# A change to a kernel

A Trainium2 kernel in Tile for eight cores. Each change is traced through the code before it is run; then its result is given, and at the end why.

## The inputs

From the reference program:

~~~python
kernel_name = 'mk_sandwich_d1_jaxref_r2_320b6b'
~~~

The reference program's inputs, by name, type and shape, before any split over the cores:

~~~text
L0_attn_x: bfloat16 [8, 1024, 512]
L0_attn_Wq: bfloat16 [512, 512]
L0_attn_bq: bfloat16 [512]
L0_attn_Wk: bfloat16 [512, 512]
L0_attn_bk: bfloat16 [512]
L0_attn_Wv: bfloat16 [512, 512]
L0_attn_bv: bfloat16 [512]
L0_attn_Wo: bfloat16 [512, 512]
L0_attn_bo: bfloat16 [512]
L0_ffn_weight: bfloat16 [512, 512]
~~~

## The kernel

This version passes the check below.

~~~python
import ml_dtypes
import numpy as np
import concourse.bass as bass
import concourse.tile as tile
from concourse import mybir
from concourse.libnrt import (
    PhysicalAddress,
    get_dma_mask_from_physical,
    logical_to_physical_core_id,
)
DT = mybir.dt
A = mybir.AluOpType
AF = mybir.ActivationFunctionType
AX = mybir.AxisListType
F32, BF, FP = DT.float32, DT.bfloat16, DT.float16
D, T, NT, NH = 512, 1024, 8, 16
EPS = 1e-5
QS = float(1.0 / np.sqrt(32.0))
MAGIC = 1536.0
def input_shard_spec():
    return {"L0_attn_x": (("core_a", "core_b", "hbm"), None, None)}
def _hadamard():
    h = np.array([[1.0]])
    while h.shape[0] < D // 2:
        h = np.block([[h, h], [h, -h]])
    return h
def _bf_consts():
    ident = np.eye(128)
    had = _hadamard().reshape(2, 128, 256).transpose(1, 0, 2).reshape(128, D)
    sel = np.zeros((128, 128))
    sel[0:2, :] = 1.0
    p, q = np.arange(128)[:, None], np.arange(64)[None, :]
    m = np.where(p >= 64, (p - 64 <= q), True).astype(np.float64)
    return np.concatenate([ident, sel] + [m] * 8 + [had], axis=1).astype(ml_dtypes.bfloat16)
def _f_consts():
    p = np.arange(128, dtype=np.float64)
    c = np.zeros((128, 8), np.float32)
    c[:, 0] = p - 96
    c[:, 2] = EPS
    c[:, 3] = -MAGIC
    c[:, 4] = np.log(1e-5 * np.sqrt(512.0))
    c[:, 5] = MAGIC
    return c
class Sched:
    ENG = "PADG"
    def __init__(self, rings):
        self.free = {e: 0.0 for e in self.ENG}
        self.mode = ""
        self.rings = rings
        self.rel = {t: [] for t in rings}
        self.ev = {}
        self.live = []
        self.n = 0
        self.busy = {}
        self.log = []
    def add(self, gen, prio=None):
        self.n += 1
        self.live.append([gen, next(gen), self.n if prio is None else prio])
    def _cand(self, r, prio):
        rdy = r["rdy"]
        for n in r["need"]:
            if n not in self.ev:
                return None
            rdy = max(rdy, self.ev[n])
        for t in set(r["alloc"]):
            n = r["alloc"].count(t)
            held = sum(q is None for q in self.rel[t])
            done = sorted(q for q in self.rel[t] if q is not None)
            k = len(done) - (self.rings[t] - held - n)
            if k > len(done):
                return None
            if k > 0:
                rdy = max(rdy, done[k - 1])
        best = None
        for e, c in r["eng"].items():
            if e == "P" and r["mode"] != self.mode:
                c += 0.11
            st = max(rdy, self.free[e])
            if best is None or st + c < best[2]:
                best = (st, (e == "P" and r["mode"] != self.mode, prio), st + c, e)
        return best
    def run(self, until=None):
        while self.live:
            best = None
            for it in self.live:
                c = self._cand(it[1], it[2])
                if c and (best is None or c[:2] < best[0][:2]):
                    best = (c, it)
            assert best, [(it[2], it[1]) for it in self.live]
            (st, _, end, e), it = best
            r = it[1]
            self.free[e] = end
            self.busy[e] = self.busy.get(e, 0.0) + end - st
            self.log.append((st, end, e, it[0].__name__, it[2]))
            if e == "P":
                self.mode = r["mode"]
            hs = []
            for t in r["alloc"]:
                self.rel[t].append(None)
                hs.append((t, len(self.rel[t]) - 1))
            for t, k in r["free"]:
                self.rel[t][k] = end + LAT
            for n in r["sets"]:
                self.ev[n] = end + LAT
            try:
                it[1] = it[0].send((e, end + LAT, hs))
            except StopIteration:
                self.live.remove(it)
LAT = 0.15
def R(eng, cost=None, rdy=0.0, need=(), alloc=(), free=(), mode="f", sets=()):
    return dict(
        eng=eng if isinstance(eng, dict) else {eng: cost},
        rdy=rdy, need=list(need), alloc=list(alloc), free=list(free), mode=mode, sets=list(sets),
    )
def kernel(tc: tile.TileContext, ins: dict, outs: list) -> None:
    nc = tc.nc
    v, g_, a, pe, sp = nc.vector, nc.gpsimd, nc.scalar, nc.tensor, nc.sync
    out = outs[0]
    x = ins["L0_attn_x"][0].rearrange("(t p) d -> p t d", p=128)
    cb = nc.inline_tensor(_bf_consts(), name="cbf")
    cf = nc.inline_tensor(_f_consts(), name="cf32")
    with (
        tc.tile_pool(name="w", bufs=1) as w,
        tc.tile_pool(name="k", bufs=3) as k,
        tc.tile_pool(name="pss", bufs=2, space=bass.MemoryType.PSUM) as pss,
        tc.tile_pool(name="psm", bufs=4, space=bass.MemoryType.PSUM) as psm,
    ):
        def ps(shape, dt=F32, name="m"):
            return psm.tile(shape, dt, name=name, tag="m")
        recv = [w.tile([128, 7, D], BF, name=f"recv{t}") for t in range(NT)]
        with tc.collective(
            replica_groups=[list(range(8))], shared_outs=[r[:] for r in recv], sems=NT
        ) as cc:
            a.preload_act_table_set("natural_log_exp_and_others")
            cbt = w.tile([128, 256 + 512 + D], BF, name="cbt")
            cft = w.tile([128, 8], F32, name="cft")
            xs = [w.tile([128, 2, D], BF, name=f"x{i}", tag="xr", bufs=4) for i in range(4)]
            W = {n: k.tile([128, 4, D], BF, name="W" + n, tag="Wn", bufs=4) for n in "qkvof"}
            dram = {n: ins[f] for n, f in dict(q="L0_attn_Wq", k="L0_attn_Wk", v="L0_attn_Wv", o="L0_attn_Wo", f="L0_ffn_weight").items()}
            bcol = {n: w.tile([128, 4], BF, name="b" + n) for n in "qkv"}
            bo0 = w.tile([128, D], BF, name="bo0")
            def wload(n, eng):
                eng.dma_start(out=W[n][:], in_=dram[n].rearrange("(a p) i -> p a i", p=128))
            sp.dma_start(out=xs[0][:], in_=x[:, 0:2, :])
            a.dma_start(out=cbt[:, 0:256], in_=cb[:, 0:256])
            wload("q", sp)
            sp.dma_start(out=xs[1][:], in_=x[:, 2:4, :])
            a.dma_start(out=cft[:], in_=cf[:, :])
            for n in "qkv":
                a.dma_start(out=bcol[n][:], in_=ins["L0_attn_b" + n].rearrange("(c p) -> p c", p=128))
            wload("k", sp)
            wload("v", sp)
            sp.dma_start(out=xs[2][:], in_=x[:, 4:6, :])
            sp.dma_start(out=xs[3][:], in_=x[:, 6:8, :])
            sp.dma_start(out=cbt[:, 256:], in_=cb[:, 256:])
            wload("o", sp)
            wload("f", sp)
            g_.memset(bo0[:], 0.0)
            sp.dma_start(out=bo0[0:1, :], in_=ins["L0_attn_bo"][None, :])
            S = Sched(dict(m=4, s=2, T=5, T3=6, P=3))
            for n, t in dict(x0=3.2, Wq=4.9, x1=5.7, Wk=7.5, Wv=9.1, x2=10.0, x3=10.8, msk=11.3, Wo=12.9, Wf=14.6).items():
                S.ev[n] = t
            S.free = dict(P=2.0, A=2.0, D=2.0, G=2.0)
            identb = cbt[:, 0:128]
            sel = cbt[:, 128:256]
            msk = cbt[:, 256:768]
            had = cbt[:, 768:].rearrange("p (c d) -> p c d", c=2)
            identh = w.tile([128, 128], FP, name="identh")
            v.tensor_copy(identh[:], identb)
            bD, _, cEps, cNM, cLF, cM = (cft[:, i : i + 1] for i in range(6))
            def evac(e, out, in_):
                if e == "A":
                    a.copy(out, in_)
                else:
                    v.tensor_copy(out, in_)
            def evac_bias(e, out, in_, bias, scale=1.0):
                if e == "A":
                    a.activation(out, in_, AF.Identity, bias=bias, scale=scale)
                elif scale == 1.0:
                    v.tensor_scalar(out, in_, bias, None, A.add)
                else:
                    v.tensor_scalar(out, in_, scale, bias, A.mult, A.add)
            WT = {n: w.tile([128, 4, D], BF if n in "qkvf" else FP, name="WT" + n) for n in "qkvof"}
            def wprep(n):
                for c2 in range(2):
                    _, t, (m,) = yield R("P", 0.62, need=["W" + n], alloc="m")
                    p_ = ps([128, 2, D], BF, name="wtp")
                    for j in range(2):
                        for o in range(4):
                            pe.transpose(p_[:, j, o * 128 : o * 128 + 128], W[n][:, o, (2 * c2 + j) * 128 : (2 * c2 + j) * 128 + 128], identb)
                    e, t, _ = yield R(dict(A=0.9, D=0.6), rdy=t, free=[m], sets=[f"WT{n}{c2}"])
                    evac(e, WT[n][:, 2 * c2 : 2 * c2 + 2, :], p_[:])
            negc = w.tile([128, 2], BF, name="negc")
            g_.memset(negc[:], -1.0 / D)
            def center(n, src, need):
                t = 0.0
                sm = k.tile([128, D], FP, name="sm", tag="sm", bufs=2)
                for o in range(3):
                    _, t, _ = yield R("G", 1.15, rdy=t, need=need)
                    g_.tensor_tensor(sm[:], sm[:] if o else src[:, 0, :], src[:, o + 1, :], A.add)
                _, t, (m,) = yield R("P", 0.3, rdy=t, alloc="m")
                pm = ps([128, 4, 2])
                for c in range(4):
                    pe.matmul(pm[:, c, :], sm[:, c * 128 : c * 128 + 128], negc[:], start=True, stop=True)
                mu = k.tile([128, 4, 2], F32, name="mu", bufs=2)
                _, tm, _ = yield R("D", 0.13, rdy=t, free=[m])
                v.tensor_copy(mu[:], pm[:])
                for c in range(4):
                    _, t, (m,) = yield R("P", 0.33, alloc="m")
                    p_ = ps([128, D], BF, name="wop")
                    for o in range(4):
                        pe.transpose(p_[:, o * 128 : o * 128 + 128], src[:, o, c * 128 : c * 128 + 128], identb)
                    e, t, _ = yield R(dict(A=0.48, D=0.34), rdy=max(t, tm), free=[m], sets=[f"WT{n}{c}"])
                    evac_bias(e, WT[n][:, c, :], p_[:], mu[:, c, 0:1])
            mv = w.tile([128, NT, 2], F32, name="mv1")
            lnv = w.tile([128, NT], F32, name="lnv")
            r1 = w.tile([128, NT], F32, name="r1")
            sgx = w.tile([128, NT], F32, name="sgx")
            e1 = w.tile([128, NT], F32, name="e1")
            xn = w.tile([128, NT, D], FP, name="xn")
            xT = [w.tile([128, 4, 512], FP, name=f"xT{h}") for h in range(2)]
            def ln1(i):
                sl = slice(2 * i, 2 * i + 2)
                _, t, _ = yield R("D", 1.4, need=[f"x{i}"])
                for t_ in (2 * i, 2 * i + 1):
                    st = k.tile([128, 6], F32, name="st1")
                    v.bn_stats(st[:], xs[i][:, t_ % 2, :])
                    v.bn_aggr(mv[:, t_, :], st[:])
                _, t, _ = yield R("A", 0.35, rdy=t)
                a.activation(lnv[:, sl], mv[:, sl, 1], AF.Ln, bias=cEps)
                a.activation(r1[:, sl], lnv[:, sl], AF.Exp, scale=-0.5)
                _, t, _ = yield R("D", 0.66, rdy=t)
                for t_ in (2 * i, 2 * i + 1):
                    v.tensor_scalar(xn[:, t_, :], xs[i][:, t_ % 2, :], mv[:, t_, 0:1], r1[:, t_ : t_ + 1], A.subtract, A.mult)
                _, t, (m,) = yield R("P", 0.62, rdy=t, alloc="m")
                p_ = ps([128, 2, 4, 128], FP, name="xtp")
                for j in range(2):
                    for c in range(4):
                        pe.transpose(p_[:, j, c, :], xn[:, 2 * i + j, c * 128 : c * 128 + 128], identh[:])
                e, t, _ = yield R(dict(A=0.9, D=0.6), rdy=t, free=[m], sets=[f"xT{i}"])
                dst = xT[i // 2][:, :, (i % 2) * 256 : (i % 2) * 256 + 256].rearrange("p c (j t) -> p j c t", j=2)
                evac(e, dst, p_[:])
                yield R("A", 0.19, rdy=t, sets=[f"sgx{i}"])
                a.activation(sgx[:, sl], lnv[:, sl], AF.Exp, scale=0.5)
                yield R("G", 0.32, rdy=t, sets=[f"e1{i}"])
                g_.tensor_tensor(e1[:, sl], r1[:, sl], r1[:, sl], A.mult)
                g_.tensor_scalar(e1[:, sl], e1[:, sl], EPS, None, A.mult)
            bqs = w.tile([128, 4], F32, name="bqs")
            bkf = w.tile([128, 4], F32, name="bkf")
            QT = [[w.tile([128, 512], FP, name=f"QT{g}{h}") for h in range(2)] for g in range(4)]
            KT = [[w.tile([128, 576], FP, name=f"KT{g}{h}") for h in range(2)] for g in range(4)]
            V1 = [w.tile([128, NH, 33], FP, name=f"V1{t}") for t in range(NT)]
            V2 = [w.tile([128, NH, 33], FP, name=f"V2{t}") for t in range(NT)]
            for t in range(NT):
                g_.memset(V1[t][:, :, 32:33], 1.0)
            g_.memset(V2[0][0:64, :, :], 0.0)
            for g in range(4):
                g_.memset(KT[g][0][:, 0:64], 0.0)
            g_.tensor_copy(bkf[:], bcol["k"][:])
            g_.tensor_scalar(bqs[:], bcol["q"][:], QS, None, A.mult)
            def qk(g, h):
                xn_ = [f"xT{2 * h}", f"xT{2 * h + 1}"]
                _, t, (m, m2) = yield R("P", 1.06, need=xn_ + ["WTq0", "WTq1"], alloc="mm")
                q_ = ps([128, 512])
                for c in range(4):
                    pe.matmul(q_[:], WT["q"][:, c, g * 128 : g * 128 + 128], xT[h][:, c, :], start=c == 0, stop=c == 3)
                tq = t
                _, t, _ = yield R("P", 1.06, need=["WTk0", "WTk1"])
                k_ = ps([128, 512])
                for c in range(4):
                    pe.matmul(k_[:], WT["k"][:, c, g * 128 : g * 128 + 128], xT[h][:, c, :], start=c == 0, stop=c == 3)
                e, _, _ = yield R(dict(A=0.48, D=0.66), rdy=tq, free=[m], sets=[f"Q{g}{h}"])
                evac_bias(e, QT[g][h][:], q_[:], bqs[:, g : g + 1], QS)
                need = [f"K{g}0"] if h else []
                e, t, _ = yield R(dict(A=0.48, D=0.66), rdy=t, need=need, free=[m2], sets=[] if h else [f"K{g}{h}"])
                evac_bias(e, KT[g][h][:, 64:], k_[:], bkf[:, g : g + 1])
                if h == 1:
                    _, t, _ = yield R("G", 0.2, rdy=t, sets=[f"K{g}{h}"])
                    g_.tensor_copy(KT[g][1][:, 0:64], KT[g][0][:, 512:576])
            def vproj(t):
                _, t_, (m,) = yield R("P", 1.06, need=[f"xT{t // 2}", "WTv0", "WTv1"], alloc="m")
                p_ = ps([128, 512])
                for c in range(4):
                    pe.matmul(p_[:], xT[t // 4][:, c, (t % 4) * 128 : (t % 4) * 128 + 128], WT["v"][:, c, :], start=c == 0, stop=c == 3)
                e, t_, _ = yield R(dict(A=0.48, D=0.66), rdy=t_, free=[m])
                evac(e, V1[t][:, :, 0:32], p_[:].rearrange("p (h d) -> p h d", h=NH))
                S.ev[f"V{t}"] = t_ + 2.6
                sp.dma_start(out=V2[t][64:128, :, :], in_=V1[t][0:64, :, :])
                if t + 1 < NT:
                    sp.dma_start(out=V2[t + 1][0:64, :, :], in_=V1[t][64:128, :, :])
            On = [w.tile([128, 4, D], FP, name=f"On{h}") for h in range(2)]
            def att(g, h, pr, extra=()):
                _, t, (sb, pb) = yield R("P", 0.42, need=[f"Q{g}{h}", f"K{g}{h}", *extra], alloc=["s", "P"], mode="r")
                P = k.tile([128, 2, 8, 64], BF, name="P", bufs=3)
                s = pss.tile([128, 2, 8, 64], F32, name="s")
                for qb in range(8):
                    for i in range(2):
                        r = slice(32 * (2 * pr + i), 32 * (2 * pr + i) + 32)
                        pe.matmul(s[:, i, qb, :], KT[g][h][r, qb * 64 : qb * 64 + 128], QT[g][h][r, qb * 64 : qb * 64 + 64], start=True, stop=True)
                _, t, _ = yield R("A", 0.95, rdy=t, free=[sb])
                a.activation(P[:], s[:], AF.Exp, bias=bD)
                e, t, _ = yield R(dict(D=0.62, G=2.2), rdy=t, need=["msk"])
                Pf = P[:].rearrange("p i m q -> p i (m q)")
                (v if e == "D" else g_).tensor_tensor(Pf, Pf, msk.unsqueeze(1).broadcast_to([128, 2, 512]), A.mult)
                _, t, (m,) = yield R("P", 0.6, rdy=t, need=[f"V{4 * h + j}" for j in range(4)], alloc="m", free=[pb], mode="c")
                o = ps([128, 4, 2, 33])
                for qb in range(8):
                    for i in range(2):
                        hd = 4 * g + 2 * pr + i
                        vv = V1 if qb % 2 else V2
                        e = qb % 2
                        pe.matmul(o[64 * e : 64 * e + 64, qb // 2, i, :], P[:, i, qb, :], vv[4 * h + qb // 2][:, hd, :], start=True, stop=True)
                _, t, _ = yield R("D", 0.45, rdy=t, free=[m], sets=[f"O{g}{h}{pr}"])
                rd = k.tile([128, 4, 2], F32, name="rd")
                v.reciprocal(rd[:], o[:, :, :, 32])
                h0 = (4 * g + 2 * pr) * 32
                dst = On[h][:, :, h0 : h0 + 64].rearrange("p t (i d) -> p t i d", i=2)
                v.tensor_tensor(dst, o[:, :, :, 0:32], rd[:].unsqueeze(3).broadcast_to([128, 4, 2, 32]), A.mult)
            brow = w.tile([128, D], FP, name="brow")
            def bias_row():
                bvb = k.tile([128, 4, 128], BF, name="bvb", tag="u", bufs=2)
                _, t, _ = yield R("D", 0.4, need=["WTo3"])
                v.tensor_copy(bvb[:], bcol["v"][:].unsqueeze(2).broadcast_to([128, 4, 128]))
                _, t, (m,) = yield R("P", 1.32, rdy=t, need=[f"WTo{c}" for c in range(4)], alloc="m")
                p_ = ps([128, D])
                for c in range(4):
                    pe.matmul(p_[:], bvb[:, c, :], WT["o"][:, c, :], start=c == 0, stop=False)
                pe.matmul(p_[:], sel, bo0[:], start=False, stop=True)
                st = k.tile([128, 6], F32, name="stb")
                m_ = k.tile([128, 2], F32, name="mvb")
                _, t, _ = yield R("D", 2.3, rdy=t, free=[m], sets=["brow"])
                v.bn_stats(st[:], p_[:])
                v.bn_aggr(m_[:], st[:])
                full = w.tile([128, D], F32, name="bfull")
                hi = k.tile([128, D], FP, name="bhi", tag="u", bufs=2)
                v.tensor_scalar(full[:], p_[:], m_[:, 0:1], None, A.subtract)
                v.tensor_copy(hi[:], full[:])
                v.tensor_tensor(brow[:], full[:], hi[:], A.subtract)
                v.tensor_copy(brow[0:1, :], hi[0:1, :])
            tt = k.tile([128, 4, D], BF, name="tt", tag="Wn", bufs=4)
            def tern():
                sc = w.tile([128, 4], F32, name="sc")
                th = w.tile([128, 4], F32, name="th")
                nth = w.tile([128, 4], F32, name="nth")
                t = 0.0
                for o in range(4):
                    _, t, _ = yield R("D", 0.6, rdy=t, need=["Wf"])
                    v.tensor_reduce(sc[:, o : o + 1], W["f"][:, o, :], AX.X, A.add, apply_absolute_value=True)
                _, t, _ = yield R("D", 0.25, rdy=t)
                v.tensor_scalar(sc[:], sc[:], 1.0 / D, 1e-5, A.mult, A.max)
                v.tensor_scalar(th[:], sc[:], 0.5, None, A.mult)
                v.tensor_scalar(nth[:], sc[:], -0.5, None, A.mult)
                for o in range(4):
                    u = k.tile([128, D], BF, name="u", tag="u", bufs=2)
                    _, t, _ = yield R("D", 0.65, rdy=t)
                    v.tensor_scalar(u[:], W["f"][:, o, :], nth[:, o : o + 1], sc[:, o : o + 1], A.is_lt, A.mult)
                    v.tensor_scalar(tt[:, o, :], W["f"][:, o, :], th[:, o : o + 1], sc[:, o : o + 1], A.is_gt, A.mult)
                    _, t, _ = yield R("G", 1.15, rdy=t, sets=[f"tt{o}"])
                    g_.tensor_tensor(tt[:, o, :], tt[:, o, :], u[:], A.subtract)
            resp = {}
            def res(t):
                if t // 2 not in resp:
                    resp[t // 2] = w.tile([128, 2, D], BF, name=f"res{t // 2}", tag="xr", bufs=4)
                return resp[t // 2][:, t % 2, :]
            def tail(ts):
                n = len(ts)
                t0 = ts[0]
                h = t0 // 4
                Rn = range(n)
                sl = slice(t0, t0 + n)
                ct = 0.31 * n
                ce = dict(A=0.07 + 0.42 * n, D=0.07 + 0.27 * n)
                def trans(src, name):
                    p_ = ps([128, n, 4, 128], FP, name=name + "p")
                    for i in Rn:
                        for c in range(4):
                            pe.transpose(p_[:, i, c, :], src(i)[:, c * 128 : c * 128 + 128], identh[:])
                    return p_, k.tile([128, n, 4, 128], FP, name=name, tag="T3", bufs=6)
                need = [f"O{g}{h}{pr}" for g in range(4) for pr in range(2)]
                _, t, (m, T, q3) = yield R("P", ct, need=need, alloc=["m", "T", "T3"])
                p_, OT = trans(lambda i: On[h][:, ts[i] % 4, :], "OT")
                e, t, _ = yield R(ce, rdy=t, free=[m])
                evac(e, OT[:], p_[:])
                ss = k.tile([128, 16, n], F32, name="ss", bufs=8)
                ys, ms, ta = [], [], []
                tq = t
                for i in Rn:
                    _, t, hs = yield R("P", 1.32, rdy=tq, need=["brow"] + [f"WTo{c}" for c in range(4)], alloc=[] if i else "m" * n, free=[q3] if i == n - 1 else [])
                    ms += hs
                    y = ps([128, D], name="y")
                    pe.matmul(y[:], sel, brow[:], start=True, stop=False)
                    for c in range(4):
                        pe.matmul(y[:], OT[:, i, c, :], WT["o"][:, c, :], start=False, stop=c == 3)
                    ys.append(y)
                    _, t, _ = yield R("A", 0.58, rdy=t)
                    junk = k.tile([128, D], BF, name="junk", tag="junk", bufs=2)
                    a.activation(junk[:], y[:], AF.Square, accum_out=ss[:, 0, i : i + 1])
                _, t, _ = yield R("A", 0.35, rdy=t)
                a.activation(ss[:, 1, :], ss[:, 0, :], AF.Ln, bias=cEps, scale=1.0 / D)
                a.activation(ss[:, 2, :], ss[:, 1, :], AF.Exp, scale=-0.5)
                xm = k.tile([128, n, D], FP, name="xm", bufs=5)
                for i in Rn:
                    _, t, _ = yield R("D", 0.68 if i else 0.8, rdy=t, free=[ms[i]])
                    if i == 0:
                        v.tensor_tensor(ss[:, 2, :], ss[:, 2, :], r1[:, sl], A.mult)
                    v.scalar_tensor_tensor(xm[:, i, :], ys[i][:], ss[:, 2, i : i + 1], xn[:, ts[i], :], A.mult, A.add)
                tx = t
                bf = k.tile([128, n, 2, D // 2], FP, name="bf", bufs=5)
                _, t, _ = yield R("D", 0.14 + 0.28 * n, rdy=t)
                xh_ = xm[:].rearrange("p n (c d) -> p n c d", c=2)
                v.tensor_tensor(bf[:, :, 0, :], xh_[:, :, 0, :], xh_[:, :, 1, :], A.add)
                v.tensor_tensor(bf[:, :, 1, :], xh_[:, :, 0, :], xh_[:, :, 1, :], A.subtract)
                _, t, (m, q3) = yield R("P", ct, rdy=t, alloc=["m", "T3"])
                p_, xmT = trans(lambda i: bf[:, i, :, :].rearrange("p c d -> p (c d)"), "xmT")
                e, tT, _ = yield R(ce, rdy=t, free=[m])
                evac(e, xmT[:], p_[:])
                for i in Rn:
                    _, t, _ = yield R("A", 0.62, rdy=tx)
                    junk2 = k.tile([128, D], BF, name="junk2", tag="junk", bufs=2)
                    a.activation(junk2[:], xm[:, i, :], AF.Square, accum_out=ss[:, 3, i : i + 1])
                _, t, _ = yield R("D", 0.12, rdy=t, need=[f"e1{j // 2}" for j in ts])
                v.scalar_tensor_tensor(ss[:, 4, :], ss[:, 3, :], 1.0 / D, e1[:, sl], A.mult, A.add)
                _, tl, _ = yield R("A", 0.35, rdy=t)
                a.activation(ss[:, 5, :], ss[:, 4, :], AF.Ln)
                a.activation(ss[:, 6, :], ss[:, 5, :], AF.Exp, bias=cLF, scale=0.5)
                _, t, (sb,) = yield R("P", 0.56 * n, rdy=tT, alloc="s", need=["msk"], free=[q3])
                xh2 = pss.tile([128, n, D], F32, name="xh", tag="s")
                for i in Rn:
                    for c in range(4):
                        pe.matmul(xh2[:, i, (c // 2) * 256 : (c // 2) * 256 + 256], xmT[:, i, c, :], had[:, c % 2, :], start=c % 2 == 0, stop=c % 2 == 1)
                _, t, _ = yield R("D", 0.08 + 0.55 * n, rdy=t)
                for i in Rn:
                    v.tensor_reduce(ss[:, 7, i : i + 1], xh2[:, i, :], AX.X, A.max, apply_absolute_value=True)
                _, t, _ = yield R("D", 0.3, rdy=max(t - LAT, tl))
                v.tensor_tensor(ss[:, 8, :], ss[:, 7, :], ss[:, 6, :], A.max)
                v.tensor_scalar(ss[:, 8, :], ss[:, 8, :], 1.0 / 7.0, None, A.mult)
                v.reciprocal(ss[:, 9, :], ss[:, 8, :])
                qm = k.tile([128, n, D], FP, name="qm", bufs=5)
                for i in Rn:
                    e, t, _ = yield R(dict(D=0.66, A=0.62), rdy=t, free=[sb] if i == n - 1 else [])
                    if e == "D":
                        v.tensor_scalar(qm[:, i, :], xh2[:, i, :], ss[:, 9, i : i + 1], MAGIC, A.mult, A.add)
                    else:
                        a.activation(qm[:, i, :], xh2[:, i, :], AF.Identity, bias=cM, scale=ss[:, 9, i : i + 1])
                _, t, (m, q3) = yield R("P", ct, rdy=t, alloc=["m", "T3"])
                p_, qT = trans(lambda i: qm[:, i, :], "qT")
                _, t, _ = yield R("D", 0.07 + 0.27 * n, rdy=t, free=[m])
                v.tensor_scalar(qT[:], p_[:], -MAGIC, 7.0, A.add, A.min)
                tT = t
                yield R("D", 0.26)
                v.tensor_tensor(ss[:, 10, :], ss[:, 9, :], ss[:, 9, :], A.mult)
                v.tensor_tensor(ss[:, 11, :], ss[:, 10, :], ss[:, 4, :], A.mult)
                x1 = k.tile([128, n, D], FP, name="x1", bufs=5)
                f2 = None
                for i in Rn:
                    _, t, hs = yield R("P", 1.06, rdy=tT, need=[f"WTf{c}" for c in range(4)], alloc=[] if i else ["s"], free=[q3] if i == n - 1 else [])
                    if i == 0:
                        (sb,) = hs
                        f2 = pss.tile([128, n, D], F32, name="f", tag="s")
                    for c in range(4):
                        pe.matmul(f2[:, i, :], qT[:, i, c, :], WT["f"][:, c, :], start=c == 0, stop=c == 3)
                    yield R("A", 0.54)
                    a.activation(x1[:, i, :], xm[:, i, :], AF.Identity, bias=mv[:, ts[i], 0:1], scale=sgx[:, ts[i] : ts[i] + 1])
                    _, t, _ = yield R("A", 0.58, rdy=t)
                    junk3 = k.tile([128, D], BF, name="junk3", tag="junk", bufs=2)
                    a.activation(junk3[:], f2[:, i, :], AF.Square, accum_out=ss[:, 12, i : i + 1])
                _, t, _ = yield R("D", 0.12, rdy=t)
                v.scalar_tensor_tensor(ss[:, 13, :], ss[:, 11, :], EPS * D * D, ss[:, 12, :], A.mult, A.add)
                _, t, _ = yield R("A", 0.35, rdy=t)
                a.activation(ss[:, 14, :], ss[:, 13, :], AF.Ln, scale=1.0 / D)
                a.activation(ss[:, 15, :], ss[:, 14, :], AF.Exp, scale=-0.5)
                for i in Rn:
                    _, t, _ = yield R("D", 0.68, rdy=t, free=[sb, T] if i == n - 1 else [])
                    v.scalar_tensor_tensor(res(ts[i]), f2[:, i, :], ss[:, 15, i : i + 1], x1[:, i, :], A.mult, A.add)
            S.add(ln1(0))
            S.add(ln1(1))
            S.add(wprep("q"))
            S.add(wprep("k"))
            S.add(wprep("v"))
            S.add(qk(0, 0))
            for t in range(4):
                S.add(vproj(t))
            for pr in range(2):
                S.add(att(0, 0, pr))
            S.add(qk(1, 0))
            S.add(ln1(2))
            for pr in range(2):
                S.add(att(1, 0, pr))
            S.add(qk(2, 0))
            S.add(ln1(3))
            for pr in range(2):
                S.add(att(2, 0, pr))
            S.add(qk(3, 0))
            for pr in range(2):
                S.add(att(3, 0, pr))
            S.add(center("o", W["o"], ["Wo"]))
            S.add(bias_row())
            for g in range(2):
                S.add(qk(g, 1))
            S.add(tern())
            for t in range(4, 8):
                S.add(vproj(t))
            for g in range(2, 4):
                S.add(qk(g, 1))
            S.add(center("f", tt, [f"tt{o}" for o in range(4)]))
            for g in range(4):
                for pr in range(2):
                    S.add(att(g, 1, pr))
            for t in range(NT):
                S.add(tail([t]))
            with tc.manual_schedule(engines={mybir.EngineType.PE, mybir.EngineType.Activation, mybir.EngineType.DVE, mybir.EngineType.Pool}):
                S.run()
            EST = max(S.free.values())
            def routes(arm):
                lg = arm.logical
                base = lg - lg % 8
                phys = [logical_to_physical_core_id(base + r, arm.node_id_4) for r in range(8)]
                return lg % 8, phys
            for arm in tc.SwitchCoreId([mybir.EngineType.Pool, mybir.EngineType.SP], n=256):
                rank, phys = routes(arm)
                if rank:
                    root = PhysicalAddress.from_phys(phys[0], node_id=arm.node_id_4)
                    mask = get_dma_mask_from_physical(phys[rank], phys[0])
                    for t in range(NT):
                        cc.remote_dma(
                            recv[t][:, rank - 1, :],
                            res(t),
                            remote_sem=cc.sems[t],
                            pid=root.pnc,
                            routing_id=root.rid,
                            dma_engine_mask=mask,
                        )
                else:
                    cc.wait_entry_barrier(synchronizes=[r[:] for r in recv])
                    inc = sum(get_dma_mask_from_physical(phys[r], phys[0]).bit_count() for r in range(1, 8))
                    for t in range(NT):
                        sp.dma_start(out=out[0, t * 128 : t * 128 + 128, :], in_=res(t))
                        cc.wait_inc(cc.sems[t], inc, acquire=[recv[t][:]])
                        sp.dma_start(
                            out=out[1:8, t * 128 : t * 128 + 128, :].rearrange("r p d -> p r d"),
                            in_=recv[t][:],
                        )
~~~

## The check

Each version is built for the chip and then run in the instruction-level simulator with its race detector on. The run must end, and the outputs must be finite and agree with the reference within bounds. A version can fail by a data race, a semaphore race, a deadlock, NaN or inf, wrong values, a read of memory that it has not written, or a refusal by the build. The simulator fills memory that was never written with NaN and refuses most reads of bytes that still belong to an earlier tile. Tile gives a tile its slot at its first write; tiles of one tag take their slots in the order in which the code first writes them, while other ready work may be reordered; a deadlock over slots is found when the kernel is built.

## Change 1, to the kernel above

~~~diff
--- before.py
+++ after.py
@@ -17,6 +17,7 @@
 EPS = 1e-5
 QS = float(1.0 / np.sqrt(32.0))
 MAGIC = 1536.0
+SAFE = 22.0
 def input_shard_spec():
     return {"L0_attn_x": (("core_a", "core_b", "hbm"), None, None)}
 def _hadamard():
@@ -31,7 +32,12 @@
     sel[0:2, :] = 1.0
     p, q = np.arange(128)[:, None], np.arange(64)[None, :]
     m = np.where(p >= 64, (p - 64 <= q), True).astype(np.float64)
-    return np.concatenate([ident, sel] + [m] * 8 + [had], axis=1).astype(ml_dtypes.bfloat16)
+    blk = (np.arange(128)[:, None] // 32 == np.arange(32)[None, :] // 8).astype(np.float64)
+    one = np.ones((128, 32))
+    return np.concatenate([ident, sel, blk, one] + [m] * 8 + [had], axis=1).astype(ml_dtypes.bfloat16)
+def _causal_decay():
+    d = np.arange(128)[:, None] + 896 - np.arange(1024)[None, :]
+    return np.where(d >= 0, -d.astype(np.float64), -1e30).astype(np.float32)
 def _f_consts():
     p = np.arange(128, dtype=np.float64)
     c = np.zeros((128, 8), np.float32)
@@ -119,6 +125,7 @@
     x = ins["L0_attn_x"][0].rearrange("(t p) d -> p t d", p=128)
     cb = nc.inline_tensor(_bf_consts(), name="cbf")
     cf = nc.inline_tensor(_f_consts(), name="cf32")
+    cd = nc.inline_tensor(_causal_decay(), name="cdecay")
     with (
         tc.tile_pool(name="w", bufs=1) as w,
         tc.tile_pool(name="k", bufs=3) as k,
@@ -132,7 +139,7 @@
             replica_groups=[list(range(8))], shared_outs=[r[:] for r in recv], sems=NT
         ) as cc:
             a.preload_act_table_set("natural_log_exp_and_others")
-            cbt = w.tile([128, 256 + 512 + D], BF, name="cbt")
+            cbt = w.tile([128, 320 + 512 + D], BF, name="cbt")
             cft = w.tile([128, 8], F32, name="cft")
             xs = [w.tile([128, 2, D], BF, name=f"x{i}", tag="xr", bufs=4) for i in range(4)]
             W = {n: k.tile([128, 4, D], BF, name="W" + n, tag="Wn", bufs=4) for n in "qkvof"}
@@ -142,7 +149,7 @@
             def wload(n, eng):
                 eng.dma_start(out=W[n][:], in_=dram[n].rearrange("(a p) i -> p a i", p=128))
             sp.dma_start(out=xs[0][:], in_=x[:, 0:2, :])
-            a.dma_start(out=cbt[:, 0:256], in_=cb[:, 0:256])
+            a.dma_start(out=cbt[:, 0:320], in_=cb[:, 0:320])
             wload("q", sp)
             sp.dma_start(out=xs[1][:], in_=x[:, 2:4, :])
             a.dma_start(out=cft[:], in_=cf[:, :])
@@ -152,19 +159,21 @@
             wload("v", sp)
             sp.dma_start(out=xs[2][:], in_=x[:, 4:6, :])
             sp.dma_start(out=xs[3][:], in_=x[:, 6:8, :])
-            sp.dma_start(out=cbt[:, 256:], in_=cb[:, 256:])
+            sp.dma_start(out=cbt[:, 320:], in_=cb[:, 320:])
             wload("o", sp)
             wload("f", sp)
             g_.memset(bo0[:], 0.0)
             sp.dma_start(out=bo0[0:1, :], in_=ins["L0_attn_bo"][None, :])
-            S = Sched(dict(m=4, s=2, T=5, T3=6, P=3))
+            S = Sched(dict(m=4, s=2, T=5, T3=6, P=3, sq=1, u=2))
             for n, t in dict(x0=3.2, Wq=4.9, x1=5.7, Wk=7.5, Wv=9.1, x2=10.0, x3=10.8, msk=11.3, Wo=12.9, Wf=14.6).items():
                 S.ev[n] = t
             S.free = dict(P=2.0, A=2.0, D=2.0, G=2.0)
             identb = cbt[:, 0:128]
             sel = cbt[:, 128:256]
-            msk = cbt[:, 256:768]
-            had = cbt[:, 768:].rearrange("p (c d) -> p c d", c=2)
+            blk = cbt[:, 256:288]
+            one = cbt[:, 288:289]
+            msk = cbt[:, 320:832]
+            had = cbt[:, 832:].rearrange("p (c d) -> p c d", c=2)
             identh = w.tile([128, 128], FP, name="identh")
             v.tensor_copy(identh[:], identb)
             bD, _, cEps, cNM, cLF, cM = (cft[:, i : i + 1] for i in range(6))
@@ -316,10 +325,79 @@
                 h0 = (4 * g + 2 * pr) * 32
                 dst = On[h][:, :, h0 : h0 + 64].rearrange("p t (i d) -> p t i d", i=2)
                 v.tensor_tensor(dst, o[:, :, :, 0:32], rd[:].unsqueeze(3).broadcast_to([128, 4, 2, 32]), A.mult)
+            nm = w.tile([128, 4], F32, name="nm")
+            flag = w.tile([1, 1], DT.int32, name="flag")
+            def norms(i, h):
+                X = KT if i else QT
+                off = 64 if i else 0
+                sqs, hq = [], None
+                for g in range(4):
+                    _, t, hs = yield R("G", 1.15, need=[f"{'QK'[i]}{g}{h}"], alloc=[] if g else ["sq"])
+                    hq = hq or hs[0]
+                    sq = k.tile([128, 512], BF, name="sq", tag="sq", bufs=4)
+                    src = X[g][h][:, off : off + 512]
+                    g_.tensor_tensor(sq[:], src, src, A.mult)
+                    sqs.append(sq)
+                _, t, (m,) = yield R("P", 0.4, rdy=t, alloc="m", mode="n", free=[hq])
+                p_ = ps([128, 512], name="nrm")
+                for g in range(4):
+                    pe.matmul(p_[32 * g : 32 * g + 32, :], blk, sqs[g][:], start=True, stop=True, tile_position=(0, 32 * g))
+                _, t, _ = yield R("D", 0.6, rdy=t, free=[m], sets=[f"nm{i}{h}"])
+                v.tensor_reduce(nm[:, 2 * i + h : 2 * i + h + 1], p_[:], AX.X, A.max)
+            def bound():
+                _, t, _ = yield R("D", 0.4, need=[f"nm{i}{h}" for i in range(2) for h in range(2)])
+                c = k.tile([128, 4], F32, name="bc", bufs=1)
+                ok = k.tile([128, 1], BF, name="ok", bufs=1)
+                v.tensor_tensor(c[:, 0:2], nm[:, 0:4:2], nm[:, 1:4:2], A.max)
+                v.tensor_tensor(c[:, 2:3], c[:, 0:1], c[:, 1:2], A.mult)
+                v.tensor_scalar(ok[:], c[:, 2:3], SAFE * SAFE, None, A.is_le)
+                _, t, (m,) = yield R("P", 0.15, rdy=t, alloc="m")
+                p_ = ps([1, 1], name="okp")
+                pe.matmul(p_[:], ok[:], one, start=True, stop=True)
+                _, t, _ = yield R("D", 0.15, rdy=t, free=[m], sets=["flag"])
+                v.tensor_scalar(flag[:], p_[:], -1.0, 128.0, A.mult, A.add)
+            def full_attention():
+                tbl = k.tile([128, 1024], F32, name="tbl", tag="Wn", bufs=4)
+                a.dma_start(out=tbl[:], in_=cd[:, :])
+                for t in range(NT):
+                    L = 128 * (t + 1)
+                    for hd in range(NH):
+                        g, r = hd // 4, slice(32 * (hd % 4), 32 * (hd % 4) + 32)
+                        sc_ = k.tile([128, 1024], F32, name="fs", tag="Wn", bufs=4)
+                        for j in range((L + 511) // 512):
+                            n_ = min(512, L - 512 * j)
+                            p_ = ps([128, 512], name="fsp")
+                            pe.matmul(p_[:, :n_], QT[g][t // 4][r, (t % 4) * 128 : (t % 4) * 128 + 128], KT[g][j][r, 64 : 64 + n_], start=True, stop=True)
+                            c0 = 1024 - L + 512 * j
+                            v.tensor_tensor(sc_[:, 512 * j : 512 * j + n_], p_[:, :n_], tbl[:, c0 : c0 + n_], A.add)
+                        mx = k.tile([128, 4], F32, name="mx")
+                        v.tensor_reduce(mx[:, 0:1], sc_[:, :L], AX.X, A.max)
+                        v.tensor_scalar(mx[:, 1:2], mx[:, 0:1], -1.0, None, A.mult)
+                        P = k.tile([128, 1024], BF, name="fP", tag="P", bufs=3)
+                        a.activation(P[:, :L], sc_[:, :L], AF.Exp, bias=mx[:, 1:2])
+                        p_ = ps([128, 8, 128], BF, name="fpt")
+                        for kt in range(t + 1):
+                            pe.transpose(p_[:, kt, :], P[:, kt * 128 : kt * 128 + 128], identb)
+                        PT = k.tile([128, 8, 128], BF, name="fPT", tag="P", bufs=3)
+                        a.copy(PT[:, : t + 1, :], p_[:, : t + 1, :])
+                        o = ps([128, 33], name="fo")
+                        for kt in range(t + 1):
+                            pe.matmul(o[:], PT[:, kt, :], V1[kt][:, hd, :], start=kt == 0, stop=kt == t)
+                        v.reciprocal(mx[:, 2:3], o[:, 32:33])
+                        v.tensor_scalar(On[t // 4][:, t % 4, 32 * hd : 32 * hd + 32], o[:, 0:32], mx[:, 2:3], None, A.mult)
+            def guard():
+                need = [f"O{g}{h}{pr}" for g in range(4) for h in range(2) for pr in range(2)]
+                yield R("P", 0.2, need=need + ["flag"], sets=["safe"])
+                S.free["A"] += 0.2
+                S.free["D"] += 0.2
+                E = mybir.EngineType
+                bad = nc.values_load(flag[0:1, 0:1], engines=(E.PE, E.Activation, E.DVE, E.SP, E.Pool), min_val=0, max_val=128)
+                with tc.If(bad > 0, preferred_fallthrough_block=False):
+                    full_attention()
             brow = w.tile([128, D], FP, name="brow")
             def bias_row():
+                _, t, hu = yield R("D", 0.4, need=["WTo3"], alloc="uu")
                 bvb = k.tile([128, 4, 128], BF, name="bvb", tag="u", bufs=2)
-                _, t, _ = yield R("D", 0.4, need=["WTo3"])
                 v.tensor_copy(bvb[:], bcol["v"][:].unsqueeze(2).broadcast_to([128, 4, 128]))
                 _, t, (m,) = yield R("P", 1.32, rdy=t, need=[f"WTo{c}" for c in range(4)], alloc="m")
                 p_ = ps([128, D])
@@ -328,7 +406,7 @@
                 pe.matmul(p_[:], sel, bo0[:], start=False, stop=True)
                 st = k.tile([128, 6], F32, name="stb")
                 m_ = k.tile([128, 2], F32, name="mvb")
-                _, t, _ = yield R("D", 2.3, rdy=t, free=[m], sets=["brow"])
+                _, t, _ = yield R("D", 2.3, rdy=t, free=[m] + hu, sets=["brow"])
                 v.bn_stats(st[:], p_[:])
                 v.bn_aggr(m_[:], st[:])
                 full = w.tile([128, D], F32, name="bfull")
@@ -351,11 +429,11 @@
                 v.tensor_scalar(th[:], sc[:], 0.5, None, A.mult)
                 v.tensor_scalar(nth[:], sc[:], -0.5, None, A.mult)
                 for o in range(4):
+                    _, t, hu = yield R("D", 0.65, rdy=t, alloc="u")
                     u = k.tile([128, D], BF, name="u", tag="u", bufs=2)
-                    _, t, _ = yield R("D", 0.65, rdy=t)
                     v.tensor_scalar(u[:], W["f"][:, o, :], nth[:, o : o + 1], sc[:, o : o + 1], A.is_lt, A.mult)
                     v.tensor_scalar(tt[:, o, :], W["f"][:, o, :], th[:, o : o + 1], sc[:, o : o + 1], A.is_gt, A.mult)
-                    _, t, _ = yield R("G", 1.15, rdy=t, sets=[f"tt{o}"])
+                    _, t, _ = yield R("G", 1.15, rdy=t, sets=[f"tt{o}"], free=hu)
                     g_.tensor_tensor(tt[:, o, :], tt[:, o, :], u[:], A.subtract)
             resp = {}
             def res(t):
@@ -376,7 +454,7 @@
                         for c in range(4):
                             pe.transpose(p_[:, i, c, :], src(i)[:, c * 128 : c * 128 + 128], identh[:])
                     return p_, k.tile([128, n, 4, 128], FP, name=name, tag="T3", bufs=6)
-                need = [f"O{g}{h}{pr}" for g in range(4) for pr in range(2)]
+                need = ["safe"]
                 _, t, (m, T, q3) = yield R("P", ct, need=need, alloc=["m", "T", "T3"])
                 p_, OT = trans(lambda i: On[h][:, ts[i] % 4, :], "OT")
                 e, t, _ = yield R(ce, rdy=t, free=[m])
@@ -405,7 +483,7 @@
                         v.tensor_tensor(ss[:, 2, :], ss[:, 2, :], r1[:, sl], A.mult)
                     v.scalar_tensor_tensor(xm[:, i, :], ys[i][:], ss[:, 2, i : i + 1], xn[:, ts[i], :], A.mult, A.add)
                 tx = t
-                bf = k.tile([128, n, 2, D // 2], FP, name="bf", bufs=5)
+                bf = k.tile([128, n, 2, D // 2], FP, name="bf", tag="bq", bufs=5)
                 _, t, _ = yield R("D", 0.14 + 0.28 * n, rdy=t)
                 xh_ = xm[:].rearrange("p n (c d) -> p n c d", c=2)
                 v.tensor_tensor(bf[:, :, 0, :], xh_[:, :, 0, :], xh_[:, :, 1, :], A.add)
@@ -435,7 +513,7 @@
                 v.tensor_tensor(ss[:, 8, :], ss[:, 7, :], ss[:, 6, :], A.max)
                 v.tensor_scalar(ss[:, 8, :], ss[:, 8, :], 1.0 / 7.0, None, A.mult)
                 v.reciprocal(ss[:, 9, :], ss[:, 8, :])
-                qm = k.tile([128, n, D], FP, name="qm", bufs=5)
+                qm = k.tile([128, n, D], FP, name="qm", tag="bq", bufs=5)
                 for i in Rn:
                     e, t, _ = yield R(dict(D=0.66, A=0.62), rdy=t, free=[sb] if i == n - 1 else [])
                     if e == "D":
@@ -506,6 +584,11 @@
             for g in range(4):
                 for pr in range(2):
                     S.add(att(g, 1, pr))
+            for h in range(2):
+                for i in range(2):
+                    S.add(norms(i, h), prio=10.5 + h * 20)
+            S.add(bound(), prio=30.5)
+            S.add(guard())
             for t in range(NT):
                 S.add(tail([t]))
             with tc.manual_schedule(engines={mybir.EngineType.PE, mybir.EngineType.Activation, mybir.EngineType.DVE, mybir.EngineType.Pool}):
~~~

### Trace

1. The diff, hunk by hunk.
   - `SAFE`, and `_bf_consts` gains `blk` and `one`; new `_causal_decay`, inlined as `cd`.
   - `cbt` grows to `320 + 512 + D`; both loads split at 320; `blk`, `one`, `msk` and `had` are re-sliced.
   - `Sched` gains rings `sq=1` and `u=2`.
   - New `nm`, `flag`, `norms`, `bound`, `full_attention` and `guard` use tags `sq`, `m`, `Wn`, `P`, `mx`, `bc` and `ok`.
   - `bias_row` and `tern` take and free `u` in the model; two `tile()` calls move past a yield.
   - `tail` needs only `"safe"`; `bf` and `qm` share tag `bq`, 5 slots.
   - Four `norms`, one `bound` and one `guard` are added before the tails.

2. Constants. The concatenation gives 128+128+32+32+512+512 = 1344 columns; `cbt` has 320+512+512 = 1344. The first load covers 0:320, so `identb`, `sel`, `blk` (256:288) and `one` (288:289) arrive together. `msk` is 320:832 and `had` is 832:1344, 512 columns each. No slice is stale.

3. Space. Merging `bf` and `qm` removes five slots of 1024 bytes, 5120 bytes. Added are `sq` 4×1024 = 4096, `cbt` 128, and the small tiles `nm`, `flag`, `bc`, `ok` and three `mx`, about 224 with each padded to 32 bytes. The sum is 4448, below 5120. The branch's large tiles reuse tags: `tbl` and `fs` are 4096 bytes like a `Wn` slot (4×512×2); `fP` and `fPT` are 2048 like `P`. PSUM tags do not grow: `fpt` is 8×128×2 = 2048 bytes, one bank.

4. Can the shared `bq` tag deadlock? In one tail, `bf` is written and then read by the transposes `trans(lambda i: bf[...])`; only later in the same generator is `qm` first written. A tail thus holds at most one of the two in emission order. Ring `T=5` is taken at the tail's first request and freed at its last (`free=[sb, T]`), so at most five tails are open. When a tail opens its `qm`, its own `bf` readers are already emitted, and the other four hold at most four slots. The suspicion closes.

5. Ring `u`. `alloc="uu"` becomes two entries. With `held=0`, `_cand` gives k = len(done)-(2-0-2) = len(done), allowed; with one held, k exceeds len(done) and the request waits. `hu` is a list, and `[m] + hu` frees both after `bvb` and `hi`. `tern` takes one and frees it with the Pool subtract, so it never waits while holding one. No cycle.

6. Ring `sq`. The first trip (g=0) takes the ring and trips 1 to 3 take nothing; four tiles fill `bufs=4`. The PE request frees `hq`, then emits the four matmuls that read them. The next `norms` can be granted only after that. The holder waits on `Q` or `K` events, and `qk` needs no `sq`, so no cycle arises. `S.add(..., prio=10.5)` only calls `next(gen)`, which stops before any instruction.

7. Who writes what `norms` reads? `QT[g][h][:, 0:512]` is written before `Q{g}{h}` is set. `KT[g][h][:, 64:576]` is written by `evac_bias`, whose event (h=0), or the later Pool copy's event (h=1), is awaited. All are SBUF, so the Pool multiply is legal; the output is bf16 and no sum is accumulated there.

8. Norm matmuls. `blk` has K=128, M=32; `sqs[g]` is 128×512; output `p_[32g:32g+32]` is 512 fp32, one bank. Each has `tile_position=(0, 32 * g)`. The Trainium skill's TensorE page says the column tile is the output's start partition, at 0/32/64/96: g=3 gives 96, which matches. Does one `start=True` clear another group's bits? The PSUM page makes the zero region bank × written quadrant, and the four are in different quadrants. Different column tiles may share a bank on disjoint partitions. VectorE reads afterwards through a tracked dependency.

9. `bound`. Columns of `nm` are 2i+h: Q in 0,1 and K in 2,3. `nm[:, 0:4:2]` is columns 0 and 2, and `nm[:, 1:4:2]` is 1 and 3, so `c[:,0]` is the Q maximum and `c[:,1]` the K maximum. All four columns are awaited via `nm{i}{h}`. `ok` holds 0 or 1; the 128-row matmul with `one` counts exactly; 128 gives flag 0, and any failure gives 1 to 128, inside `max_val=128`. `flag` is SBUF and written before `values_load`.

10. Does the branch compute the right thing if taken? The decay index: with c0 = 1024-L+512j, d = p+896-(1024-L+k) = p+128t-k, with L=128(t+1). Entries below zero get -1e30. The normal path's bias `p - 96` differs from k-q by a term constant over each softmax row, so it is the same decay of slope 1. For t=0, L=128 and one block; t=4, L=640 gives n_=512 then 128; t=7 gives 512 and 512. `sc_[:, :L]` is fully written, and the copy reads only `: t + 1` of `p_`. `KT[g][j][r, 64:64+n_]` is in range. `V1` has its ones column from the memsets. Values are right whether taken or not.

11. Slots inside the branch. `Wn`: first writes go q, k, v, o, f, tt, tbl, fs. Could `tt` still be live? `norms(·,1)` has prio 30.5, ahead of `center("f")` (about 35) on Pool, so `center` may straddle the guard. Then `tt` holds one `Wn` slot and three remain; at most one `m` bank is held and three remain. All `att` are emitted by then, so `P` is free. Slot starvation is unlikely unless `center` straddles the guard.

12. Does `tail` lose an order by dropping its `O` events? `guard` awaits all 16 `O` events and `flag` before setting `safe`. The real ordering is Tile's tracking of `On`: writes in `att`, writes in the branch, reads by PE after. Event order in `Sched` affects only emission.

13. Does `Sched` stall? `guard` needs `O` events and `flag`; none of their producers needs `safe`, since only tails do. The tails set no event that earlier generators wait for. The assert on `best` is not met.

14. The branch under `manual_schedule`: `tc.If` over five engines, with SP scheduled outside the manual set and an Activation DMA inside. Tile schedules an If as one unit and generates its semaphores; how it balances waits for a skipped body is not in the printed lines. Nothing printed shows a conflict: SP has only the `V2` copies earlier and the sends later.

15. Weighing. Shapes, constants, events and space all close, and the slots likely do. The riskiest new access is the set of `On` writes inside the conditional branch, read by tails; it closes through `need=["safe"]`, set by `guard`, plus Tile's tracking. The residual doubt is the builder's handling of the branch and register loads. The forecast is a pass.

Verdict before the run: it passes the check (chance of passing: 73 in 100).

### Result

The version passed the check.

## Why change 1 passed

A near version deadlocked:

~~~text
concourse.bass_interp.DeadlockException: Deadlock detected!
Tile sq_486 (needed by I-487, InstTensorTensor from kernel.py::338) is waiting for a slot of tag 'sq' (without tag= or offset=, a tile's tag is its name) of pool 'k' (bufs=5); all of that tag's slots are held by sq_361, sq_378, sq_428, sq_446, sq_474.
Tile bvb_223 (needed by I-564, InstTensorCopy from kernel.py::400) is waiting for a slot of tag 'u' of pool 'k' (bufs=2); all of that tag's slots are held by u_458, u_526.
If the tiles on a line above must be live at the same time, raise bufs= for their tag or give some of them another tag.
[cut]
~~~

From that version to this one (the hunks that bear on the fault; one other is left out):

~~~diff
--- before.py
+++ after.py
@@ -165,5 +165,5 @@
             g_.memset(bo0[:], 0.0)
             sp.dma_start(out=bo0[0:1, :], in_=ins["L0_attn_bo"][None, :])
-            S = Sched(dict(m=4, s=2, T=5, T3=6, P=3))
+            S = Sched(dict(m=4, s=2, T=5, T3=6, P=3, sq=1, u=2))
             for n, t in dict(x0=3.2, Wq=4.9, x1=5.7, Wk=7.5, Wv=9.1, x2=10.0, x3=10.8, msk=11.3, Wo=12.9, Wf=14.6).items():
                 S.ev[n] = t
@@ -331,12 +331,13 @@
                 X = KT if i else QT
                 off = 64 if i else 0
-                sqs, t = [], 0.0
+                sqs, hq = [], None
                 for g in range(4):
-                    _, t, _ = yield R("G", 1.15, need=[f"{'QK'[i]}{g}{h}"])
-                    sq = k.tile([128, 512], BF, name="sq", tag="sq", bufs=5)
+                    _, t, hs = yield R("G", 1.15, need=[f"{'QK'[i]}{g}{h}"], alloc=[] if g else ["sq"])
+                    hq = hq or hs[0]
+                    sq = k.tile([128, 512], BF, name="sq", tag="sq", bufs=4)
                     src = X[g][h][:, off : off + 512]
                     g_.tensor_tensor(sq[:], src, src, A.mult)
                     sqs.append(sq)
-                _, t, (m,) = yield R("P", 0.4, rdy=t, alloc="m", mode="n")
+                _, t, (m,) = yield R("P", 0.4, rdy=t, alloc="m", mode="n", free=[hq])
                 p_ = ps([128, 512], name="nrm")
                 for g in range(4):
@@ -406,5 +407,5 @@
                 st = k.tile([128, 6], F32, name="stb")
                 m_ = k.tile([128, 2], F32, name="mvb")
-                _, t, _ = yield R("D", 2.3, rdy=t, free=[m], sets=["brow"])
+                _, t, _ = yield R("D", 2.3, rdy=t, free=[m] + hu, sets=["brow"])
                 v.bn_stats(st[:], p_[:])
                 v.bn_aggr(m_[:], st[:])
@@ -429,9 +430,9 @@
                 v.tensor_scalar(nth[:], sc[:], -0.5, None, A.mult)
                 for o in range(4):
+                    _, t, hu = yield R("D", 0.65, rdy=t, alloc="u")
                     u = k.tile([128, D], BF, name="u", tag="u", bufs=2)
-                    _, t, _ = yield R("D", 0.65, rdy=t)
                     v.tensor_scalar(u[:], W["f"][:, o, :], nth[:, o : o + 1], sc[:, o : o + 1], A.is_lt, A.mult)
                     v.tensor_scalar(tt[:, o, :], W["f"][:, o, :], th[:, o : o + 1], sc[:, o : o + 1], A.is_gt, A.mult)
-                    _, t, _ = yield R("G", 1.15, rdy=t, sets=[f"tt{o}"])
+                    _, t, _ = yield R("G", 1.15, rdy=t, sets=[f"tt{o}"], free=hu)
                     g_.tensor_tensor(tt[:, o, :], tt[:, o, :], u[:], A.subtract)
             resp = {}
~~~

The easiest place to break was slots of tags whose writers the `Sched` model interleaves. In the near version the rings were only `Sched(dict(m=4, s=2, T=5, T3=6, P=3))`, so nothing bounded `sq` or `u`. Each `norms` run writes four `sq` tiles, and its four matmuls, emitted only after the fourth, read them all. With `bufs=5`, two interleaved runs can fill all five slots before either reaches its matmuls. The message says just that: `sq_486` waits while five earlier `sq` tiles hold every slot.

Here `sq=1` with `alloc=[] if g else ["sq"]` admits one run at a time, `free=[hq]` releases it at the matmul request, and `bufs=4` equals the four tiles a run needs.

Tag `u` is the message's second line: `bvb_223` waits on `u_458` and `u_526`. The near version had no `u` ring, so `bvb` and `u` were first written without a granted slot. Now `alloc="uu"` and `alloc="u"` come before the tiles, and `free=[m] + hu` and `free=hu` return them. The second line can follow from the first: `I-487`, which waits for `sq_486`, is the Pool multiply of `norms`, and a Pool queue held there also holds any later subtract that frees `u`.

The trace in hindsight. The forecast was right. Step 6 decided it: the ring admits one `norms` run of four tiles; step 5 did the same for `u`. Step 3 recounts right: `nm`, `flag`, `bc`, `ok` and three `mx` are seven tiles, 7×32 = 224, `cbt` grows by 64 columns×2 = 128, and 4096+128+224 = 4448. Step 14 is false in "SP has only the `V2` copies earlier and the sends later": `sp` also issues most input loads before the schedule, and after it core 0's stores to `out`, not the sends, which are `cc.remote_dma` calls; the verdict does not rest on this. Step 14 rested on left-out builder behaviour for the branch; the pass settles that the build accepts it, not what the chip does.

To carry over. When interleaved generators gain a group of tiles that one later instruction reads together, check that the scheduling model reserves the whole group's slots before its first write and frees them only at the emitted reader.
